# Cross-attention scores: high and low K halves stacked on the partition axis so that one full-depth matmul replaces two, with K/Q evacuation reworked to match, plus a reordered Vector prologue in the self-attention phase

A Trainium2 kernel in raw Bass, reviewed for correctness before it was run.

## The reference

~~~python
import numpy as np
import jax
import jax.numpy as jnp
def _softmax(x, axis=-1):
    return jax.nn.softmax(x, axis=axis)
def _gelu(x):
    return jax.nn.gelu(x, approximate=True)
def _silu(x):
    return jax.nn.silu(x)
def _sigmoid(x):
    return jax.nn.sigmoid(x)
def _layernorm(x, axis=-1, eps=1e-05):
    m = jnp.mean(x, axis=axis, keepdims=True)
    v = jnp.var(x, axis=axis, keepdims=True)
    return (x - m) / jnp.sqrt(v + eps)
def _scatter_add(tgt, idx, src, axis=0):
    return tgt.at[idx].add(src)
def _segment_sum(src, seg, n):
    return jax.ops.segment_sum(src, seg, n)
kernel_name = 'mk_perceiver_d1_seqx_r4_3a2d67'
def setup_inputs(seed: int=0):
    np.random.seed(seed)
    _w = jnp.asarray
    def _rec_inputs():
        import jax
        import jax.numpy as jnp
        _rk = jax.random.key(seed)
        x = -0.0002928 + 1 * jax.random.normal(jax.random.fold_in(_rk, 1), (64, 64, 256), jnp.float32)
        _lenS = 64 - jax.random.randint(jax.random.fold_in(_rk, 7), (64,), 0, max(1, 64 // 4) + 1, jnp.int32)
        _lenS2 = 256 - jax.random.randint(jax.random.fold_in(_rk, 8), (64,), 0, max(1, 256 // 4) + 1, jnp.int32)
        _ctx_1024P = jax.random.normal(jax.random.fold_in(_rk, 11), (64, 16, 256), jnp.float32)
        _ctx_1024c = jax.random.dirichlet(jax.random.fold_in(_rk, 511), 0.3 * jnp.ones((16,), jnp.float32), (64, 256))
        _ctx_1024t = jnp.einsum('bsk,bkd->bsd', _ctx_1024c, _ctx_1024P)
        _ctx_1024t = _ctx_1024t * jax.lax.rsqrt(jnp.mean(jnp.square(_ctx_1024t)) + 1e-12) * 0.953939
        ctx_1024 = -1.39393e-06 + 0.999914 * (_ctx_1024t + 0.3 * jax.random.normal(jax.random.fold_in(_rk, 611), (64, 256, 256), jnp.float32))
        return (x, ctx_1024)
    x, ctx_1024 = _rec_inputs()
    def _L0_xattn_setup():
        import jax, jax.numpy as jnp
        import numpy as np
        D_MODEL = 256
        N_HEADS = 16
        D_KEYS = D_MODEL // N_HEADS
        key = jax.random.key(seed)
        ks = jax.random.split(key, 11)
        B, L, S = (2, 512, 512)
        inp = {'queries': jax.random.normal(ks[0], (B, L, D_MODEL), dtype=jnp.float32), 'keys': jax.random.normal(ks[1], (B, S, D_MODEL), dtype=jnp.float32), 'values': jax.random.normal(ks[2], (B, S, D_MODEL), dtype=jnp.float32), 'Wq': jax.random.normal(ks[3], (D_MODEL, D_MODEL), dtype=jnp.float32) / np.sqrt(D_MODEL), 'bq': jax.random.normal(ks[4], (D_MODEL,), dtype=jnp.float32) / np.sqrt(D_MODEL), 'Wk': jax.random.normal(ks[5], (D_MODEL, D_MODEL), dtype=jnp.float32) / np.sqrt(D_MODEL), 'bk': jax.random.normal(ks[6], (D_MODEL,), dtype=jnp.float32) / np.sqrt(D_MODEL), 'Wv': jax.random.normal(ks[7], (D_MODEL, D_MODEL), dtype=jnp.float32) / np.sqrt(D_MODEL), 'bv': jax.random.normal(ks[8], (D_MODEL,), dtype=jnp.float32) / np.sqrt(D_MODEL), 'Wo': jax.random.normal(ks[9], (D_MODEL, D_MODEL), dtype=jnp.float32) / np.sqrt(D_MODEL), 'bo': jax.random.normal(ks[10], (D_MODEL,), dtype=jnp.float32) / np.sqrt(D_MODEL)}
        return inp
    _L0_xattn_all = _L0_xattn_setup()
    _L0_xattn_in = {k: v for k, v in _L0_xattn_all.items() if k in ('Wq', 'bq', 'Wk', 'bk', 'Wv', 'bv', 'Wo', 'bo')}
    del _L0_xattn_all
    def _L0_attn_setup():
        import jax, jax.numpy as jnp
        import numpy as np
        D_MODEL = 256
        N_HEADS = 16
        D_HEAD = D_MODEL // N_HEADS
        key = jax.random.key(seed)
        ks = jax.random.split(key, 5)
        s = 0.02
        return {'x': jax.random.normal(ks[0], (4, 512, D_MODEL), dtype=jnp.float32), 'w_qkv': jax.random.normal(ks[1], (D_MODEL, 3 * D_MODEL), dtype=jnp.float32) * s, 'b_qkv': jnp.zeros((3 * D_MODEL,), dtype=jnp.float32), 'w_out': jax.random.normal(ks[2], (D_MODEL, D_MODEL), dtype=jnp.float32) * s, 'b_out': jnp.zeros((D_MODEL,), dtype=jnp.float32)}
    _L0_attn_all = _L0_attn_setup()
    _L0_attn_in = {k: v for k, v in _L0_attn_all.items() if k in ('w_qkv', 'b_qkv', 'w_out', 'b_out')}
    del _L0_attn_all
    def _L0_ffn_setup():
        import jax, jax.numpy as jnp
        import numpy as np
        HIDDEN = 256
        INNER = 1024
        def _weight_quant(w):
            scale = 1.0 / jnp.clip(jnp.mean(jnp.abs(w)), 1e-05)
            wq = jnp.clip(jnp.round(w * scale), -1.0, 1.0) / scale
            return w + jax.lax.stop_gradient(wq - w)
        def _act_quant(x):
            scale = 127.0 / jnp.clip(jnp.max(jnp.abs(x), axis=-1, keepdims=True), 1e-05)
            xq = jnp.clip(jnp.round(x * scale), -128.0, 127.0) / scale
            return x + jax.lax.stop_gradient(xq - x)
        def _bitlinear(x, w):
            return jnp.einsum('bsi,oi->bso', _act_quant(x), _weight_quant(w))
        key = jax.random.key(seed)
        k0, k1, k2, k3 = jax.random.split(key, 4)
        x = jax.random.normal(k0, (4, 512, HIDDEN), dtype=jnp.float32)
        w_gate = jax.random.normal(k1, (INNER, HIDDEN), dtype=jnp.float32) / np.sqrt(HIDDEN)
        w_up = jax.random.normal(k2, (INNER, HIDDEN), dtype=jnp.float32) / np.sqrt(HIDDEN)
        w_down = jax.random.normal(k3, (HIDDEN, INNER), dtype=jnp.float32) / np.sqrt(INNER)
        return {'x': x, 'w_gate': w_gate, 'w_up': w_up, 'w_down': w_down}
    _L0_ffn_all = _L0_ffn_setup()
    _L0_ffn_in = {k: v for k, v in _L0_ffn_all.items() if k in ('w_gate', 'w_up', 'w_down')}
    del _L0_ffn_all
    return {'x': x, 'ctx_1024': ctx_1024, 'L0_xattn_Wq': _L0_xattn_in['Wq'], 'L0_xattn_bq': _L0_xattn_in['bq'], 'L0_xattn_Wk': _L0_xattn_in['Wk'], 'L0_xattn_bk': _L0_xattn_in['bk'], 'L0_xattn_Wv': _L0_xattn_in['Wv'], 'L0_xattn_bv': _L0_xattn_in['bv'], 'L0_xattn_Wo': _L0_xattn_in['Wo'], 'L0_xattn_bo': _L0_xattn_in['bo'], 'L0_attn_w_qkv': _L0_attn_in['w_qkv'], 'L0_attn_b_qkv': _L0_attn_in['b_qkv'], 'L0_attn_w_out': _L0_attn_in['w_out'], 'L0_attn_b_out': _L0_attn_in['b_out'], 'L0_ffn_w_gate': _L0_ffn_in['w_gate'], 'L0_ffn_w_up': _L0_ffn_in['w_up'], 'L0_ffn_w_down': _L0_ffn_in['w_down']}
def reference(x, ctx_1024, L0_xattn_Wq, L0_xattn_bq, L0_xattn_Wk, L0_xattn_bk, L0_xattn_Wv, L0_xattn_bv, L0_xattn_Wo, L0_xattn_bo, L0_attn_w_qkv, L0_attn_b_qkv, L0_attn_w_out, L0_attn_b_out, L0_ffn_w_gate, L0_ffn_w_up, L0_ffn_w_down):
    import jax
    import jax.numpy as jnp
    def _L0_xattn_ref(queries, keys, values, Wq, bq, Wk, bk, Wv, bv, Wo, bo):
        import jax, jax.numpy as jnp
        import numpy as np
        D_MODEL = 256
        N_HEADS = 16
        D_KEYS = D_MODEL // N_HEADS
        B, L, _ = queries.shape
        S = keys.shape[1]
        H, E = (N_HEADS, D_KEYS)
        scale = E ** (-0.5)
        q = (queries @ Wq.T + bq).reshape(B, L, H, E)
        k = (keys @ Wk.T + bk).reshape(B, S, H, E)
        v = (values @ Wv.T + bv).reshape(B, S, H, E)
        scores = jnp.einsum('blhe,bshe->bhls', q, k)
        attn = jax.nn.softmax(scores * scale, axis=-1)
        out = jnp.einsum('bhls,bshe->blhe', attn, v).reshape(B, L, H * E)
        return out @ Wo.T + bo
    def _L0_attn_ref(x, w_qkv, b_qkv, w_out, b_out):
        import jax, jax.numpy as jnp
        import numpy as np
        D_MODEL = 256
        N_HEADS = 16
        D_HEAD = D_MODEL // N_HEADS
        B, T, C = x.shape
        qkv = x @ w_qkv + b_qkv
        q, k, v = jnp.split(qkv, 3, axis=-1)
        def heads(t):
            return t.reshape(B, T, N_HEADS, D_HEAD).transpose(0, 2, 1, 3)
        q, k, v = (heads(q), heads(k), heads(v))
        att = jnp.einsum('bhqd,bhkd->bhqk', q, k) / jnp.sqrt(jnp.float32(D_HEAD))
        causal = jnp.tril(jnp.ones((T, T), dtype=bool))
        att = jnp.where(causal, att, -jnp.inf)
        att = jax.nn.softmax(att, axis=-1)
        y = jnp.einsum('bhqk,bhkd->bhqd', att, v)
        y = y.transpose(0, 2, 1, 3).reshape(B, T, C)
        return y @ w_out + b_out
    def _L0_ffn_ref(x, w_gate, w_up, w_down):
        import jax, jax.numpy as jnp
        import numpy as np
        HIDDEN = 256
        INNER = 1024
        def _weight_quant(w):
            scale = 1.0 / jnp.clip(jnp.mean(jnp.abs(w)), 1e-05)
            wq = jnp.clip(jnp.round(w * scale), -1.0, 1.0) / scale
            return w + jax.lax.stop_gradient(wq - w)
        def _act_quant(x):
            scale = 127.0 / jnp.clip(jnp.max(jnp.abs(x), axis=-1, keepdims=True), 1e-05)
            xq = jnp.clip(jnp.round(x * scale), -128.0, 127.0) / scale
            return x + jax.lax.stop_gradient(xq - x)
        def _bitlinear(x, w):
            return jnp.einsum('bsi,oi->bso', _act_quant(x), _weight_quant(w))
        gate = jax.nn.silu(_bitlinear(x, w_gate))
        up = _bitlinear(x, w_up)
        return _bitlinear(gate * up, w_down)
    x = x + _L0_xattn_ref(_layernorm(x, axis=-1), ctx_1024, ctx_1024, L0_xattn_Wq, L0_xattn_bq, L0_xattn_Wk, L0_xattn_bk, L0_xattn_Wv, L0_xattn_bv, L0_xattn_Wo, L0_xattn_bo)
    x = x + _L0_attn_ref(_layernorm(x, axis=-1), L0_attn_w_qkv, L0_attn_b_qkv, L0_attn_w_out, L0_attn_b_out)
    x = x + _L0_ffn_ref(_layernorm(x, axis=-1), L0_ffn_w_gate, L0_ffn_w_up, L0_ffn_w_down)
    return x
_drawn_inputs = setup_inputs
def setup_inputs(seed=0):
    import zlib
    import numpy as np
    out = dict(_drawn_inputs(seed))
    spreads = {'L0_attn_b_qkv': (0.0, 0.287), 'L0_attn_b_out': (0.0, 0.1)}
    factors = {'L0_xattn_bq': 4.361, 'L0_xattn_bk': 8.0}
    for name, (base, spread) in spreads.items():
        noise = np.random.default_rng([zlib.crc32(name.encode()), seed]).standard_normal(out[name].shape)
        drawn = base * np.exp(spread * noise) if base else spread * noise
        out[name] = jnp.asarray(drawn.astype(out[name].dtype))
    for name, factor in factors.items():
        out[name] = (out[name] * factor).astype(out[name].dtype)
    return out
~~~

## The kernel before

This version passed the check below.

Parts that the change does not touch are left out, as marked.

~~~python
import concourse.bass as bass
from concourse import mybir
from contextlib import ExitStack
F32 = mybir.dt.float32
BF16 = mybir.dt.bfloat16
F32R = mybir.dt.float32r
ALU = mybir.AluOpType
ACT = mybir.ActivationFunctionType
AX = mybir.AxisListType
P = 128
L = 64
S = 256
D = 256
H = 16
E = D // H
KT = D // P
PAIRS = H // 2
INNER = 1024
IT = INNER // P
EPS = 1e-5
ROUND = 12582912.0
def block_kernel(nc, x, ctx_t, wq, bq, wk, bk, wv, bv, wo, bo, w_qkv, b_qk, b_v2, w_out, b_out,
                 w_gate, w_up, w_down, ident, q_mask, q_mask8, o_mask, i_mask, h_mask, causal, out):
    B = x.shape[0]
    NT = B * L // P
# ... lines 26 to 29 left out
    with ctx:
        def sb(name, shape, dt=F32):
            return ctx.enter_context(nc.sbuf_tensor(name, shape, dt))
        def sem(name):
            return ctx.enter_context(nc.semaphore(name))
        psum = ctx.enter_context(nc.psum_tensor("psum", [P, 8, 512], F32))
# ... lines 36 to 50 left out
        bq_sb = sb("bq_sb", [P, KT])
        bk_sb = sb("bk_sb", [P, KT])
        bv_sb = sb("bv_sb", [P, D])
        bo_sb = sb("bo_sb", [P, D])
        wqkv_sb = sb("wqkv_sb", [P, KT, 3 * D])
        bqk_sb = sb("bqk_sb", [P, 2 * KT])
        bv2_sb = sb("bv2_sb", [P, D])
        wout_sb = sb("wout_sb", [P, KT, D])
        bout_sb = sb("bout_sb", [P, D])
        x_all = sb("x_all", [P, NT, D])
        stat = sb("stat", [P, 6])
        mv = sb("mv", [P, 2])
        vare = sb("vare", [P, 1])
        rstd = sb("rstd", [P, 1])
        xn = sb("xn", [P, D])
        x_sb = sb("x_sb", [P, D])
        c_sb = [sb(f"c_sb{s}", [P, KT, S]) for s in range(2)]
        ch = [sb(f"ch{s}", [P, KT, S], F32R) for s in range(2)]
        cl = [sb(f"cl{s}", [P, KT, S], F32R) for s in range(2)]
        xnT = sb("xnT", [P, KT, P])
        qh, ql = sb("qh", [P, KT, P], F32R), sb("ql", [P, KT, P], F32R)
        qbh = [sb(f"qbh{s}", [P, KT, 4, L], F32R) for s in range(2)]
        qbl = [sb(f"qbl{s}", [P, KT, 4, L], F32R) for s in range(2)]
        kh_sb, kl_sb = sb("kh_sb", [P, KT, S], F32R), sb("kl_sb", [P, KT, S], F32R)
        v_sb = [sb(f"v_sb{s}", [P, 2, D]) for s in range(2)]
        nmax = sb("nmax", [P, PAIRS])
        rsum = sb("rsum", [P, PAIRS])
        rinv = sb("rinv", [P, PAIRS])
        probs = sb("probs", [P, PAIRS, S])
        probsT = sb("probsT", [P, PAIRS, 2, P])
        rm = sb("rm", [P, KT, P])
        r_sb = sb("r_sb", [P, KT, 2, L])
        o_prod = sb("o_prod", [P, KT, 2, L])
        oT = sb("oT", [P, KT, P])
        qkT = [sb(f"qkT{s}", [P, 2 * KT, P]) for s in range(2)]
        qbd8 = [sb(f"qbd8{s}", [P, KT, 8, P]) for s in range(2)]
        v2b = [sb(f"v2b{s}", [P, D]) for s in range(2)]
        v2 = sb("v2", [P, 2, D])
        id_b = sb("id_b", [P, P], BF16)
# ... lines 90 to 124 left out
        def on_all(b):
            return b.rearrange("(a n) -> a n", a=1).to_broadcast([P, D])
        k_of = lambda w: w.rearrange("(k p) o -> p k o", p=P)
        SET1 = [(wq_sb[:], k_of(wq)), (bq_sb[:], bq), (id_sb[:], ident),
                (wk_sb[:], k_of(wk)), (bk_sb[:], bk), (qm_sb[:], q_mask),
                (wv_sb[:], k_of(wv)), (bv_sb[:], on_all(bv)), (om_sb[:], o_mask), (hm_sb[:], h_mask),
                (wo_sb[:], k_of(wo)), (bo_sb[:], on_all(bo))]
# ... lines 132 to 134 left out
                (ca_sb[:], causal)]
        SET3 = [(w_raw[0][:].rearrange("p (k n) -> p k n", k=KT), k_of(w_gate)),
                (w_raw[1][:].rearrange("p (k n) -> p k n", k=KT), k_of(w_up)),
                (w_raw[2][:].rearrange("p (k n) -> p k n", k=IT), k_of(w_down))]
        x_in = sem("x_in")
        c_in = [sem(f"c_in{s}") for s in range(2)]
        stats = sem("stats")
        rstd_done = sem("rstd_done")
        xn_done = sem("xn_done")
        xb_done = sem("xb_done")
        xt_mm = sem("xt_mm")
        xt_ev = sem("xt_ev")
        q_mm = sem("q_mm")
        q_ev = sem("q_ev")
        ql_ev = sem("ql_ev")
        qbd_done = sem("qbd_done")
        ch_done = sem("ch_done")
        cl_done = sem("cl_done")
        k_mm = sem("k_mm")
        k_ev = sem("k_ev")
        kl_ev = sem("kl_ev")
        w_split = sem("w_split")
        v_mm = sem("v_mm")
        v_ev = sem("v_ev")
        s_mm = sem("s_mm")
        max_done = sem("max_done")
        exp_done = sem("exp_done")
        inv_done = sem("inv_done")
        rm_done = sem("rm_done")
        r_mm = sem("r_mm")
        r_ev = sem("r_ev")
        t_mm = sem("t_mm")
        pt_dve = sem("pt_dve")
        pt_act = sem("pt_act")
        pv_mm = sem("pv_mm")
        op_done = sem("op_done")
        o_ev = sem("o_ev")
        y_mm = sem("y_mm")
        y_ev = sem("y_ev")
        kp, vp, op, mp = bank[0], bank[1], bank[2], bank[3]
        sp = bank[4:8]
        k_ps = kp.rearrange("p (m s) -> p m s", m=KT)
        v_ps = vp.rearrange("p (m s) -> p m s", m=2)
        o_ps = op[:, 0:KT * P].rearrange("p (m h q) -> p m h q", m=KT, h=2)
        r_ps = kp[:, 0:D].rearrange("p (k t) -> p k t", k=KT)
        xt_ps = mp[:, 0:D].rearrange("p (k t) -> p k t", k=KT)
        q_ps = mp[:, D:2 * D].rearrange("p (m t) -> p m t", m=KT)
        y_ps = mp[:, 0:D]
        rows = lambda g: slice(64 * (g % 2), 64 * (g % 2) + 64)
        def pe_xt(pe, t):
            pe.wait_ge(xn_done, t + 1)
            if not isinstance(t, int) or t > 1:
                pe.wait_ge(y_ev, t - 1)
            for k in range(KT):
                last = nc.tensor.transpose(xt_ps[:, k, :], xn[:, k * P:(k + 1) * P], id_sb[:])
            last.then_inc(xt_mm, 1)
        def pe_q(pe, t):
            pe.wait_ge(xt_ev, t + 1)
            for m in range(KT):
                for k in range(KT):
                    last = nc.tensor.matmul(q_ps[:, m, :], wq_sb[:, k, m * P:(m + 1) * P],
                                            xnT[:, k, :], start=k == 0, stop=k == KT - 1)
            last.then_inc(q_mm, 1)
        def pe_k(pe, t, s):
            b = t * 2 + s
            pe.wait_ge(ch_done, b + 1)
            pe.wait_ge(cl_done, b + 1)
            pe.wait_ge(kl_ev, b * 2)
            if not isinstance(t, int) or t > 0:
                pe.wait_ge(r_ev, b - 1)
            for m in range(KT):
                cols = slice(m * P, (m + 1) * P)
                for n, (w, c) in enumerate(((wkh, ch), (wkh, cl), (wkl, ch))):
                    for k in range(KT):
                        last = nc.tensor.matmul(k_ps[:, m, :], w[:, k, cols], c[s][:, k, :],
                                                start=n + k == 0, stop=n == 2 and k == KT - 1)
            last.then_inc(k_mm, 1)
        def pe_v(pe, t, s):
            b = t * 2 + s
            pe.wait_ge(ch_done, b + 1)
            pe.wait_ge(cl_done, b + 1)
            pe.wait_ge(v_ev, b)
            for kh in range(2):
                keys = slice(kh * P, (kh + 1) * P)
                for n, (c, w) in enumerate(((ch, wvh), (ch, wvl), (cl, wvh))):
                    for k in range(KT):
                        last = nc.tensor.matmul(v_ps[:, kh, :], c[s][:, k, keys], w[:, k, :],
                                                start=n + k == 0, stop=n == 2 and k == KT - 1)
            last.then_inc(v_mm, 1)
        def pe_scores(pe, t, s):
            b = t * 2 + s
            pe.wait_ge(k_ev, b * 2 + 2)
            pe.wait_ge(kl_ev, b * 2 + 2)
            pe.wait_ge(qbd_done, b * 2 + 2)
            for g in range(4):
                m = g // 2
                if not isinstance(b, int) or b > 0:
                    pe.wait_ge((pt_dve, pt_act)[g % 2], b * 2 + m - 1)
                for u in range(2):
                    for n, (q, k) in enumerate(((qbh, kh_sb), (qbh, kl_sb), (qbl, kh_sb))):
                        last = nc.tensor.matmul(
                            sp[g][:, u * S:(u + 1) * S],
                            q[s][rows(g), m, 2 * u:2 * u + 2, :].rearrange("p a q -> p (a q)"),
                            k[rows(g), m, :], start=n == 0, stop=n == 2)
                last.then_inc(s_mm, 1)
        def pe_transpose(pe, t, s):
            b = t * 2 + s
            for g in range(4):
                pe.wait_ge(exp_done, b * 8 + 2 * g + 2)
                for u in range(2):
                    for kh in range(2):
                        c = (2 * u + kh) * P
                        last = nc.tensor.transpose(sp[g][:, c:c + P],
                                                   probs[:, 2 * g + u, kh * P:(kh + 1) * P], id_sb[:])
                last.then_inc(t_mm, 1)
        def pe_r(pe, t, s, last_one=False):
            b = t * 2 + s
            pe.wait_ge(rm_done, b + 1)
            if not last_one:
                pe.wait_ge(kl_ev, b * 2 + 4)
            for m in range(KT):
                last = nc.tensor.transpose(r_ps[:, m, :], rm[:, m, :], id_sb[:])
            last.then_inc(r_mm, 1)
        def pe_pv(pe, t, s):
            b = t * 2 + s
            pe.wait_ge(v_ev, b + 1)
            pe.wait_ge(o_ev, b)
            for m in range(KT):
                pe.wait_ge(pt_dve, b * 2 + m + 1)
                pe.wait_ge(pt_act, b * 2 + m + 1)
                for kh in range(2):
                    for c in range(4):
                        j = 4 * m + c
                        last = nc.tensor.matmul(op[32 * c:32 * c + 32, m * P:(m + 1) * P],
                                                v_sb[s][:, kh, 32 * j:32 * j + 32],
                                                probsT[:, j, kh, :], start=kh == 0, stop=kh == 1)
            last.then_inc(pv_mm, 1)
        def pe_out(pe, t, last_tile):
            pe.wait_ge(o_ev, t * 2 + 2)
            pe.wait_ge(ql_ev, t * 2 + (2 if last_tile else 4))
            for k in range(KT):
                last = nc.tensor.matmul(y_ps, oT[:, k, :], wo_sb[:, k, :],
                                        start=k == 0, stop=k == KT - 1)
            last.then_inc(y_mm, 1)
        def dve_stats(v, t, src, arrived=None):
            if arrived is not None:
                v.wait_ge(arrived[0], arrived[1])
            v.wait_ge(stats_s[0], t * 3)
# ... lines 283 to 286 left out
            v.wait_ge(stats_s[0], t * 3 + 2)
            v.wait_ge(rstd_s[0], t)
            nc.vector.tensor_scalar(vare[:], mv[:, 1:2], EPS, None, ALU.add).then_inc(stats_s[0], 1)
        stats_s, xn_s, rstd_s = [stats], [xn_done], [rstd_done]
        def dve_xn(v, t, src, free, per_tile=1):
            v.wait_ge(rstd_s[0], t + 1)
            v.wait_ge(free, t * per_tile)
            nc.vector.tensor_scalar(xn[:], src, mv[:, 0:1], rstd[:, 0:1],
                                    ALU.subtract, ALU.mult).then_inc(xn_s[0], 1)
        def dve_v(v, t, s):
            v.wait_ge(v_mm, t * 2 + s + 1)
            nc.vector.tensor_tensor(v_sb[s][:], v_ps, bv_sb[:].unsqueeze(1).to_broadcast([P, 2, D]),
                                    ALU.add).then_inc(v_ev, 1)
        def dve_k(v, t, s):
            b = t * 2 + s
            v.wait_ge(k_ev, b * 2 + 2)
            for m in range(KT):
                nc.vector.scalar_tensor_tensor(kl_sb[:, m, :], k_ps[:, m, :], bk_sb[:, m:m + 1],
                                               kh_sb[:, m, :].bitcast(F32), ALU.add,
                                               ALU.subtract).then_inc(kl_ev, 1)
        def dve_q(v, t):
            v.wait_ge(qbd_done, t * 4)
            v.wait_ge(q_ev, t * 2 + 2)
            for m in range(KT):
                nc.vector.scalar_tensor_tensor(ql[:, m, :], q_ps[:, m, :], bq_sb[:, m:m + 1],
                                               qh[:, m, :].bitcast(F32), ALU.add,
                                               ALU.subtract).then_inc(ql_ev, 1)
        def dve_pt(v, t, s):
            b = t * 2 + s
            for g in (0, 2):
                v.wait_ge(t_mm, b * 4 + g + 1)
                nc.vector.tensor_copy(probsT[:, 2 * g:2 * g + 2, :, :].rearrange("p a b c -> p (a b c)"),
                                      sp[g]).then_inc(pt_dve, 1)
        def dve_inverse(v, t, s):
            b = t * 2 + s
            v.wait_ge(exp_done, b * 8 + 8)
            v.wait_ge(rm_done, b)
            nc.vector.reciprocal(rinv[:], rsum[:]).then_inc(inv_done, 1)
        def dve_o(v, t, s):
            b = t * 2 + s
            v.wait_ge(pv_mm, b + 1)
            v.wait_ge(r_ev, b + 1)
            v.wait_ge(o_ev, b)
            nc.vector.tensor_tensor(o_prod[:], o_ps, r_sb[:], ALU.mult).then_inc(op_done, 1)
            v.wait_ge(op_done, b + 1)
            nc.vector.tensor_tensor(oT[:, :, s * L:(s + 1) * L], o_prod[:, :, 0, :],
                                    o_prod[:, :, 1, :], ALU.add).then_inc(o_ev, 1)
        def dve_y(v, t):
            v.wait_ge(y_mm, t + 1)
            v.wait_ge(xb_done, t + 1)
            r = x_all[:, bass.ds(t, 1), :].rearrange("p a d -> p (a d)")
            nc.vector.tensor_tensor(r, y_ps, r, ALU.add).then_inc(y_ev, 1)
        def dve_max(v, t, s):
            b = t * 2 + s
            for g in range(4):
                v.wait_ge(s_mm, b * 4 + g + 1)
                nc.vector.tensor_reduce(nmax[:, 2 * g:2 * g + 2],
                                        sp[g].rearrange("p (u s) -> p u s", u=2), AX.X, ALU.max,
                                        negate=True).then_inc(max_done, 1)
        def act_xt(a, t):
            a.wait_ge(xt_mm, t + 1)
            nc.scalar.activation(xnT[:], xt_ps, ACT.Copy).then_inc(xt_ev, 1)
        def act_q(a, t):
            a.wait_ge(q_mm, t + 1)
            a.wait_ge(qbd_done, t * 4)
            a.wait_ge(ql_ev, t * 2)
            for m in range(KT):
                nc.scalar.activation(qh[:, m, :], q_ps[:, m, :], ACT.Identity,
                                     bias=bq_sb[:, m:m + 1]).then_inc(q_ev, 1)
        def act_c(a, t, s):
            a.wait_ge(c_in[s], (t + 1) * 16)
            if not isinstance(t, int) or t > 0:
                a.wait_ge(v_mm, t * 2 + s - 1)
                a.wait_ge(k_mm, t * 2 + s - 1)
            nc.scalar.activation(ch[s][:], c_sb[s][:], ACT.Copy).then_inc(ch_done, 1)
        def act_k(a, t, s):
            a.wait_ge(k_mm, t * 2 + s + 1)
            for m in range(KT):
                nc.scalar.activation(kh_sb[:, m, :], k_ps[:, m, :], ACT.Identity,
                                     bias=bk_sb[:, m:m + 1]).then_inc(k_ev, 1)
        def act_pt(a, t, s):
            b = t * 2 + s
            for g in (1, 3):
                a.wait_ge(t_mm, b * 4 + g + 1)
                nc.scalar.activation(probsT[:, 2 * g:2 * g + 2, :, :].rearrange("p a b c -> p (a b c)"),
                                     sp[g], ACT.Copy).then_inc(pt_act, 1)
        def act_r(a, t, s):
            b = t * 2 + s
            a.wait_ge(r_mm, b + 1)
            a.wait_ge(op_done, b)
            nc.scalar.activation(r_sb[:].rearrange("p m h q -> p m (h q)"), r_ps,
                                 ACT.Copy).then_inc(r_ev, 1)
        def act_exp(a, t, s, before=None):
            b = t * 2 + s
            a.wait_ge(inv_done, b)
            for g in range(4):
                if g == 3 and before is not None:
                    act_r(a, *before)
                a.wait_ge(max_done, b * 4 + g + 1)
                for u in range(2):
                    j = 2 * g + u
                    nc.scalar.activation(probs[:, j, :], sp[g][:, u * S:(u + 1) * S], ACT.Exp,
                                         bias=nmax[:, j:j + 1],
                                         accum_out=rsum[:, j:j + 1]).then_inc(exp_done, 1)
        def pool_rstd(p, t):
            p.wait_ge(stats_s[0], t * 3 + 3)
            p.wait_ge(xn_s[0], t)
            nc.gpsimd.tensor_tensor(rstd[:], vare[:], minus_half[:], ALU.pow).then_inc(rstd_s[0], 1)
        def pool_xb(p, t):
            p.wait_ge(x_in, (t + 1) * 16)
            nc.gpsimd.tensor_tensor(x_all[:, bass.ds(t, 1), :].rearrange("p a d -> p (a d)"),
                                    x_sb[:], bo_sb[:], ALU.add).then_inc(xb_done, 1)
        def pool_qbd(p, t, s):
            if not isinstance(t, int) or t > 0:
                p.wait_ge(s_mm, t * 8 + 4 * s - 4)
            for q, qb, ready in ((qh, qbh, q_ev), (ql, qbl, ql_ev)):
                p.wait_ge(ready, t * 2 + 2)
                nc.gpsimd.tensor_tensor(
                    qb[s][:], q[:, :, s * L:(s + 1) * L].bitcast(F32).unsqueeze(2)
                    .to_broadcast([P, KT, 4, L]),
                    qm_sb[:].unsqueeze(1).unsqueeze(3).to_broadcast([P, KT, 4, L]),
                    ALU.mult).then_inc(qbd_done, 1)
        def pool_c(p, t, s):
            p.wait_ge(ch_done, t * 2 + s + 1)
            nc.gpsimd.tensor_tensor(cl[s][:], c_sb[s][:], ch[s][:].bitcast(F32),
                                    ALU.subtract).then_inc(cl_done, 1)
        def pool_rm(p, t, s):
            b = t * 2 + s
            p.wait_ge(inv_done, b + 1)
            p.wait_ge(r_mm, b)
            nc.gpsimd.tensor_tensor(rm[:].rearrange("p m (c e) -> p (m c) e", c=4),
                                    rinv[:].unsqueeze(2).to_broadcast([P, PAIRS, 2 * E]),
                                    hm_sb[:].unsqueeze(1).to_broadcast([P, PAIRS, 2 * E]),
                                    ALU.mult).then_inc(rm_done, 1)
        with nc.Block() as block:
            @block.sync
            def _(sp_):
# ... lines 424 to 432 left out
                with sp_.Fori(0, NT - 1) as t:
# ... lines 434 to 437 left out
                    for s in range(2):
                        sp_.wait_ge(ch_done, t * 2 + s + 1)
                        sp_.wait_ge(cl_done, t * 2 + s + 1)
                        sp_.dma_start(c_sb[s][:], c_v[bass.ds(t + 1, 1), s].rearrange(
                            "a p k s -> (a p) k s")).then_inc(c_in[s], 16)
            @block.tensor
            def _(pe):
                pe.wait_ge(w1_in, 16 * len(SET1))
# ... lines 446 to 451 left out
                def body(t, first, last):
# ... lines 453 to 470 left out
                    pe_pv(pe, t, 1)
                body(0, True, False)
                with pe.Fori(1, NT - 1) as t:
                    body(t, False, False)
                body(NT - 1, False, True)
                pe_out(pe, NT - 1, True)
            @block.vector
            def _(v):
                nc.vector.memset(minus_half[:], -0.5).then_inc(const_set, 1)
                nc.vector.memset(ones[:], 1.0).then_inc(const_set, 1)
                dve_stats(v, 0, x_sb[:], (x_in, 16))
                dve_xn(v, 0, x_sb[:], xt_mm)
                v.wait_ge(w1_in, 16 * len(SET1))
                for n, (w, h, l) in enumerate(((wk_sb, wkh, wkl), (wv_sb, wvh, wvl))):
                    nc.vector.tensor_copy(h[:], w[:]).then_inc(w_split, 1)
                    v.wait_ge(w_split, 2 * n + 1)
                    nc.vector.tensor_tensor(l[:], w[:], h[:].bitcast(F32),
                                            ALU.subtract).then_inc(w_split, 1)
                dve_q(v, 0)
                dve_k(v, 0, 0)
                dve_v(v, 0, 0)
                dve_max(v, 0, 0)
                def body(t, first, last):
                    if not first:
                        dve_o(v, t - 1, 1)
                    if not last:
                        dve_stats(v, t + 1, x_sb[:], (x_in, (t + 2) * 16))
                    dve_inverse(v, t, 0)
                    if not last:
                        dve_xn(v, t + 1, x_sb[:], xt_mm)
                    dve_v(v, t, 1)
                    dve_k(v, t, 1)
# ... lines 503 to 513 left out
                    if not last:
                        dve_max(v, t + 1, 0)
                body(0, True, False)
                with v.Fori(1, NT - 1) as t:
                    body(t, False, False)
                body(NT - 1, False, True)
                dve_o(v, NT - 1, 1)
                dve_y(v, NT - 1)
            @block.scalar
            def _(a):
# ... lines 524 to 546 left out
                with a.Fori(1, NT - 1) as t:
                    body(t, False)
                body(NT - 1, True)
                act_r(a, NT - 1, 1)
            @block.gpsimd
# ... lines 552 to 629 left out
        def pe_wsum(pe, t):
            pe.wait_ge(wabs_done, 3)
            pe.wait_ge(o2_ev, t * 2)
            nc.tensor.matmul(ws_ps, ones[:], w_abs[:], start=True, stop=True).then_inc(wsum_mm, 1)
        def dve_wscale(v):
            v.wait_ge(wsum_mm, 1)
# ... lines 636 to 643 left out
        def dve_wternary(v, i):
# ... lines 645 to 648 left out
            for n in range(2):
                half = slice(n * INNER, (n + 1) * INNER)
                nc.vector.tensor_scalar(wb[i][:, half], w_raw[i][:, half], -ROUND, None,
                                        ALU.add).then_inc(wq_step, 1)
        def pe_xt2(pe, t):
            pe.wait_ge(xn2_done, t + 1)
            pe.wait_ge(v2b_done, t)
            for k in range(KT):
                last = nc.tensor.transpose(xq_ps[:, k, :], xn[:, k * P:(k + 1) * P], id_sb[:])
            last.then_inc(xt2_mm, 1)
        def pe_qkv2(pe, t):
            pe.wait_ge(xt2_ev, t + 1)
# ... lines 661 to 666 left out
            for k in range(KT):
                last = nc.tensor.matmul(v2_ps, xnT[:, k, :], wqkv_sb[:, k, 2 * D:3 * D],
                                        start=k == 0, stop=k == KT - 1)
            last.then_inc(v2_mm, 1)
        def pe_scores2(pe, t, par):
# ... lines 672 to 674 left out
            for m in range(KT):
                nc.tensor.matmul(sc_ps[m], id_b[:], ca_b[:].rearrange("p a b -> p (a b)"),
                                 start=True, stop=False)
                for hl in range(8):
                    for i in range(2):
                        c = ((hl // 2) * 2 + i) * L
                        last = nc.tensor.matmul(
                            sc_ps[m][L * (hl % 2):L * (hl % 2) + L, c:c + L],
                            qbd8[par][:, m, hl, i * L:(i + 1) * L],
# ... lines 684 to 686 left out
        def pe_transpose2(pe, t):
            pe.wait_ge(norm2_done, t + 1)
            for m in range(KT):
                for c in range(4):
                    last = nc.tensor.transpose(
                        pt_ps[m][:, c * P:(c + 1) * P],
                        sc[:, 8 * m + 2 * c:8 * m + 2 * c + 2, :].rearrange("p a b -> p (a b)"),
                        id_sb[:])
                last.then_inc(t2_mm, 1)
        def pe_pv2(pe, t):
# ... lines 697 to 699 left out
            for m in range(KT):
                pe.wait_ge(pt2_ev, t * 2 + m + 1)
                for i in range(2):
                    for c in range(4):
                        j = 4 * m + c
                        last = nc.tensor.matmul(o2_ps[i][32 * c:32 * c + 32, m * P:(m + 1) * P],
                                                v2[:, i, 32 * j:32 * j + 32], p2T[:, j, :],
                                                start=True, stop=True)
            last.then_inc(pv2_mm, 1)
        def pe_out2(pe, t):
            pe.wait_ge(o2_ev, t * 2 + 2)
            for k in range(KT):
                last = nc.tensor.matmul(y2_ps, oT2[:, k, :], wout_sb[:, k, :],
                                        start=k == 0, stop=k == KT - 1)
            last.then_inc(y2_mm, 1)
# ... lines 715 to 718 left out
        def dve_sub2(v, t):
            v.wait_ge(max2_done, t + 1)
            v.wait_ge(t2_mm, t * 2)
            nc.vector.tensor_tensor(sc[:], both, nmax2[:].unsqueeze(2).to_broadcast([P, 16, L]),
                                    ALU.subtract).then_inc(sub_done, 1)
        def dve_sum2(v, t):
            v.wait_ge(exp2_done, t + 1)
            nc.vector.tensor_reduce(rsum2[:], sc[:], AX.X, ALU.add).then_inc(sum2_done, 1)
            v.wait_ge(sum2_done, t + 1)
            nc.vector.reciprocal(rinv2[:], rsum2[:]).then_inc(inv2_done, 1)
        def dve_o2(v, t):
            v.wait_ge(pv2_mm, t + 1)
            for i in range(2):
# ... lines 732 to 736 left out
                nc.vector.scalar_tensor_tensor(oT2[:, :, i * L:(i + 1) * L], ps[:, :, 1, :],
                                               om_sb[:, 1:2], o_half2[:], ALU.mult,
                                               ALU.add).then_inc(o2_ev, 1)
        def dve_y2(v, t):
            v.wait_ge(y2_mm, t + 1)
            v.wait_ge(xb2_done, t + 1)
            nc.vector.tensor_tensor(at(t), y2_ps, at(t), ALU.add).then_inc(y2_ev, 1)
        def dve_v2(v, t, par):
            v.wait_ge(v2_mm, t + 1)
            if not isinstance(t, int) or t > 1:
                v.wait_ge(v2_ev, t * 2 - 2)
            nc.vector.tensor_tensor(v2b[par][:], v2_ps, bv2_sb[:], ALU.add).then_inc(v2b_done, 1)
        def act_xt2(a, t):
            a.wait_ge(xt2_mm, t + 1)
            nc.scalar.activation(xnT[:], xq_ps, ACT.Copy).then_inc(xt2_ev, 1)
        def act_qk(a, t, par):
# ... lines 753 to 755 left out
            for m in range(2 * KT):
                nc.scalar.activation(qkT[par][:, m, :], qk_ps[:, m, :], ACT.Identity,
                                     bias=bqk_sb[:, m:m + 1]).then_inc(qk_ev, 1)
        def act_v2(a, t, par):
            a.wait_ge(v2b_done, t + 1)
# ... lines 761 to 773 left out
        def pool_qbd8(p, t, par):
            for m in range(KT):
                p.wait_ge(qk_ev, t * 4 + m + 1)
                nc.gpsimd.tensor_tensor(
                    qbd8[par][:, m], qkT[par][:, m, :].unsqueeze(1).to_broadcast([P, 8, P]),
                    qm8_sb[:].unsqueeze(2).to_broadcast([P, 8, P]), ALU.mult).then_inc(qbd8_pool, 1)
        def pool_norm2(p, t):
            p.wait_ge(inv2_done, t + 1)
            nc.gpsimd.tensor_tensor(sc[:], sc[:], rinv2[:].unsqueeze(2).to_broadcast([P, 16, L]),
                                    ALU.mult).then_inc(norm2_done, 1)
        def pool_xb2(p, t):
            p.wait_ge(xn2_done, t + 1)
            nc.gpsimd.tensor_tensor(at(t), at(t), bout_sb[:], ALU.add).then_inc(xb2_done, 1)
        with nc.Block() as block:
            @block.tensor
            def _(pe):
                pe.wait_ge(w2_in, 16 * len(SET2))
# ... lines 791 to 796 left out
                pe_scores2(pe, 0, 0)
                def body(t, par, first=False, ahead3=True, ahead2=True, ahead1=True, wsum=False):
                    if ahead2:
                        pe_qkv2(pe, t + 2)
# ... lines 801 to 811 left out
                    pe_pv2(pe, t)
                body(0, 0, first=True)
                body(1, 1)
                with pe.Fori(1, NT // 2 - 2) as n:
                    body(n * 2, 0)
                    body(n * 2 + 1, 1)
                body(NT - 4, 0, wsum=True)
                body(NT - 3, 1, ahead3=False)
                body(NT - 2, 0, ahead3=False, ahead2=False)
                body(NT - 1, 1, ahead3=False, ahead2=False, ahead1=False)
                pe_out2(pe, NT - 1)
            @block.vector
            def _(v):
                v.wait_ge(w2_in, 16 * len(SET2))
                nc.vector.tensor_copy(id_b[:], id_sb[:]).then_inc(b_set, 1)
                nc.vector.tensor_copy(ca_b[:], ca_sb[:].unsqueeze(1).to_broadcast([P, 8, L]))\
                  .then_inc(b_set, 1)
                for t in range(2):
                    dve_stats(v, t, at(t))
                    dve_xn(v, t, at(t), xt2_mm)
                    dve_v2(v, t, t)
                dve_stats(v, 2, at(2))
                dve_xn(v, 2, at(2), xt2_mm)
                dve_max2(v, 0)
                dve_sub2(v, 0)
                def body(t, par, first=False, ahead3=True, ahead2=True, ahead1=True,
                         scale=False, ternary=None):
                    if ahead3:
                        dve_stats(v, t + 3, at(t + 3))
                    dve_sum2(v, t)
                    if ahead3:
                        dve_xn(v, t + 3, at(t + 3), xt2_mm)
                    if ahead2:
                        dve_v2(v, t + 2, par)
                    if scale:
                        dve_wscale(v)
                    if ternary is not None:
                        dve_wternary(v, ternary)
                    if ahead1:
# ... lines 851 to 855 left out
                    dve_o2(v, t)
                body(0, 0, first=True)
                body(1, 1)
                with v.Fori(1, NT // 2 - 2) as n:
                    body(n * 2, 0)
                    body(n * 2 + 1, 1)
                body(NT - 4, 0, scale=True)
                body(NT - 3, 1, ahead3=False, ternary=0)
                body(NT - 2, 0, ahead3=False, ahead2=False, ternary=1)
# ... lines 865 to 867 left out
            def _(a):
# ... lines 869 to 874 left out
                act_exp2(a, 0)
                def body(t, par, ahead3=True, ahead2=True, ahead1=True, sums=(), rounded=None):
                    if ahead2:
                        act_qk(a, t + 2, par)
                    for i in sums:
                        act_wabs(a, i)
                    if rounded is not None:
                        act_wround(a, rounded)
                    act_pt2(a, t)
# ... lines 884 to 898 left out
            def _(p):
# ... lines 900 to 907 left out
                pool_xb2(p, 2)
                def body(t, par, ahead3=True, ahead2=True):
                    if ahead3:
                        pool_rstd(p, t + 3)
# ... lines 912 to 952 left out
        def dve_scale_x(v, t):
            v.wait_ge(xn3_done, t + 1)
            nc.vector.tensor_reduce(amax[:], xn[:], AX.X, ALU.max,
                                    apply_absolute_value=True).then_inc(aq, 1)
            v.wait_ge(aq, t * 3 + 1)
            nc.vector.tensor_scalar(amaxc[:], amax[:], EPS, 1.0 / 127.0, ALU.max,
# ... lines 959 to 972 left out
        def dve_hmax(v, t, par):
            v.wait_ge(hid_done, t * 2 + 2)
            nc.vector.tensor_reduce(hmax[:], hid[par], AX.X, ALU.max,
                                    apply_absolute_value=True).then_inc(hqs, 1)
        def dve_scale_h(v, t):
            v.wait_ge(hqs, t * 3 + 1)
# ... lines 979 to 993 left out
        def dve_fin(v, t, par):
# ... lines 995 to 997 left out
            nc.vector.scalar_tensor_tensor(y_sb[par][:], d_ps, fd[par][:, 0:1], at(t), ALU.mult,
                                           ALU.add).then_inc(fin_done, 1)
        def act_scale_x(a, t):
            a.wait_ge(aq, t * 3 + 3)
# ... lines 1002 to 1004 left out
        def act_xqt(a, t):
            a.wait_ge(xqt_mm, t + 1)
            a.wait_ge(up_mm, t * 2)
            nc.scalar.activation(xqT[:], xqt_ps, ACT.Copy, bias=-ROUND).then_inc(xqt_ev, 1)
        def act_silu_up(a, t, par):
            a.wait_ge(fgu_done, t + 1)
# ... lines 1011 to 1032 left out
        def act_ht(a, t):
            for n in range(2):
                a.wait_ge(ht_mm, t * 2 + n + 1)
                a.wait_ge(down_mm, t)
                nc.scalar.activation(hqT[:, 4 * n:4 * n + 4, :].rearrange("p a b -> p (a b)"),
                                     h_ps[n], ACT.Copy, bias=-ROUND).then_inc(ht_ev, 1)
        def pe_xq(pe, t):
            pe.wait_ge(xq_done, t + 1)
# ... lines 1041 to 1073 left out
        with nc.Block() as block:
# ... lines 1075 to 1084 left out
            def _(pe):
# ... lines 1086 to 1088 left out
                pe_xq(pe, 1)
                def body(t, ahead2=True, ahead1=True):
                    if ahead1:
                        pe_gate_up(pe, t + 1)
# ... lines 1093 to 1108 left out
            def _(v):
                v.wait_ge(y2_ev, NT)
                for t in range(3):
# ... lines 1112 to 1116 left out
                    dve_clip_x(v, t)
                def body(t, par, ahead3=True, ahead2=True):
                    dve_hmax(v, t, par)
                    if ahead3:
# ... lines 1121 to 1145 left out
            def _(a):
# ... lines 1147 to 1151 left out
                act_scale_x(a, 2)
                def body(t, par, ahead3=True, ahead2=True, ahead1=True):
                    if ahead1:
                        act_silu_up(a, t + 1, 1 - par)
# ... lines 1156 to 1173 left out
            def _(p):
                for t in range(3):
                    pool_rstd(p, t)
                pool_hid(p, 0, 0)
                def body(t, par, ahead3=True, ahead1=True):
                    if ahead3:
                        pool_rstd(p, t + 3)
# ... lines 1181 to 1190 left out
_NAMES = ["x", "ctx_t", "wq", "bq", "wk", "bk", "wv", "bv", "wo", "bo", "w_qkv", "b_qk", "b_v2", "w_out",
          "b_out", "w_gate", "w_up", "w_down", "ident", "q_mask", "q_mask8", "o_mask", "i_mask",
          "h_mask", "causal"]
def kernel(**inputs):
# ... lines 1195 to 1218 left out
    for name, v in zip(_NAMES, laid):
        v = np.ascontiguousarray(v)
        arrays[f"in_{name}"] = v
        args.append(nc.dram_tensor(f"in_{name}", v.shape, mybir.dt.from_np(v.dtype),
                                   kind="ExternalInput").ap())
    out = nc.dram_tensor("out", a["x"].shape, F32, kind="ExternalOutput").ap()
# ... lines 1225 to 1228 left out
~~~

## The change

Each 64-row score group used three half-depth F32R matmuls: qh·kh, qh·kl and ql·kh. The change stores kh and kl of one half on the two halves of `kx[hb]` and duplicates that half of qh into `qd[hb]`, so a single 128-row matmul yields qh·(kh+kl), followed by a 64-row matmul for ql·kh. K evacuation is cut into four pieces per batch so that the Vector engine can start each low part as soon as its high part exists. In the second phase, the next tile's layernorm is moved ahead of the V evacuation in the Vector prologue.

~~~diff
--- before.py
+++ after.py
@@ -68,11 +68,12 @@
         ch = [sb(f"ch{s}", [P, KT, S], F32R) for s in range(2)]
         cl = [sb(f"cl{s}", [P, KT, S], F32R) for s in range(2)]
         xnT = sb("xnT", [P, KT, P])
         qh, ql = sb("qh", [P, KT, P], F32R), sb("ql", [P, KT, P], F32R)
-        qbh = [sb(f"qbh{s}", [P, KT, 4, L], F32R) for s in range(2)]
+        qd = [sb(f"qd{hb}", [P, KT, P], F32R) for hb in range(2)]
+        qbh = [[sb(f"qbh{s}{hb}", [P, KT, 4, L], F32R) for hb in range(2)] for s in range(2)]
         qbl = [sb(f"qbl{s}", [P, KT, 4, L], F32R) for s in range(2)]
-        kh_sb, kl_sb = sb("kh_sb", [P, KT, S], F32R), sb("kl_sb", [P, KT, S], F32R)
+        kx = [sb(f"kx{hb}", [P, KT, S], F32R) for hb in range(2)]
         v_sb = [sb(f"v_sb{s}", [P, 2, D]) for s in range(2)]
         nmax = sb("nmax", [P, PAIRS])
         rsum = sb("rsum", [P, PAIRS])
         rinv = sb("rinv", [P, PAIRS])
@@ -146,8 +147,9 @@
         xt_ev = sem("xt_ev")
         q_mm = sem("q_mm")
         q_ev = sem("q_ev")
         ql_ev = sem("ql_ev")
+        qd_done = sem("qd_done")
         qbd_done = sem("qbd_done")
         ch_done = sem("ch_done")
         cl_done = sem("cl_done")
         k_mm = sem("k_mm")
@@ -179,9 +181,10 @@
         r_ps = kp[:, 0:D].rearrange("p (k t) -> p k t", k=KT)
         xt_ps = mp[:, 0:D].rearrange("p (k t) -> p k t", k=KT)
         q_ps = mp[:, D:2 * D].rearrange("p (m t) -> p m t", m=KT)
         y_ps = mp[:, 0:D]
-        rows = lambda g: slice(64 * (g % 2), 64 * (g % 2) + 64)
+        half = lambda hb: slice(64 * hb, 64 * hb + 64)
+        rows = lambda g: half(g % 2)
         def pe_xt(pe, t):
             pe.wait_ge(xn_done, t + 1)
             if not isinstance(t, int) or t > 1:
                 pe.wait_ge(y_ev, t - 1)
@@ -198,9 +201,9 @@
         def pe_k(pe, t, s):
             b = t * 2 + s
             pe.wait_ge(ch_done, b + 1)
             pe.wait_ge(cl_done, b + 1)
-            pe.wait_ge(kl_ev, b * 2)
+            pe.wait_ge(kl_ev, b * 4)
             if not isinstance(t, int) or t > 0:
                 pe.wait_ge(r_ev, b - 1)
             for m in range(KT):
                 cols = slice(m * P, (m + 1) * P)
@@ -222,21 +225,23 @@
                                                 start=n + k == 0, stop=n == 2 and k == KT - 1)
             last.then_inc(v_mm, 1)
         def pe_scores(pe, t, s):
             b = t * 2 + s
-            pe.wait_ge(k_ev, b * 2 + 2)
-            pe.wait_ge(kl_ev, b * 2 + 2)
-            pe.wait_ge(qbd_done, b * 2 + 2)
+            pe.wait_ge(k_ev, b * 4 + 4)
+            pe.wait_ge(kl_ev, b * 4 + 4)
+            pe.wait_ge(qbd_done, b * 3 + 3)
             for g in range(4):
                 m = g // 2
                 if not isinstance(b, int) or b > 0:
                     pe.wait_ge((pt_dve, pt_act)[g % 2], b * 2 + m - 1)
                 for u in range(2):
-                    for n, (q, k) in enumerate(((qbh, kh_sb), (qbh, kl_sb), (qbl, kh_sb))):
-                        last = nc.tensor.matmul(
-                            sp[g][:, u * S:(u + 1) * S],
-                            q[s][rows(g), m, 2 * u:2 * u + 2, :].rearrange("p a q -> p (a q)"),
-                            k[rows(g), m, :], start=n == 0, stop=n == 2)
+                    heads = slice(2 * u, 2 * u + 2)
+                    out_s = sp[g][:, u * S:(u + 1) * S]
+                    nc.tensor.matmul(out_s, qbh[s][g % 2][:, m, heads, :].rearrange("p a q -> p (a q)"),
+                                     kx[g % 2][:, m, :], start=True, stop=False)
+                    last = nc.tensor.matmul(
+                        out_s, qbl[s][rows(g), m, heads, :].rearrange("p a q -> p (a q)"),
+                        kx[g % 2][rows(g), m, :], start=False, stop=True)
                 last.then_inc(s_mm, 1)
         def pe_transpose(pe, t, s):
             b = t * 2 + s
             for g in range(4):
@@ -250,9 +255,9 @@
         def pe_r(pe, t, s, last_one=False):
             b = t * 2 + s
             pe.wait_ge(rm_done, b + 1)
             if not last_one:
-                pe.wait_ge(kl_ev, b * 2 + 4)
+                pe.wait_ge(kl_ev, b * 4 + 8)
             for m in range(KT):
                 last = nc.tensor.transpose(r_ps[:, m, :], rm[:, m, :], id_sb[:])
             last.then_inc(r_mm, 1)
         def pe_pv(pe, t, s):
@@ -298,20 +303,26 @@
             nc.vector.tensor_tensor(v_sb[s][:], v_ps, bv_sb[:].unsqueeze(1).to_broadcast([P, 2, D]),
                                     ALU.add).then_inc(v_ev, 1)
         def dve_k(v, t, s):
             b = t * 2 + s
-            v.wait_ge(k_ev, b * 2 + 2)
             for m in range(KT):
-                nc.vector.scalar_tensor_tensor(kl_sb[:, m, :], k_ps[:, m, :], bk_sb[:, m:m + 1],
-                                               kh_sb[:, m, :].bitcast(F32), ALU.add,
-                                               ALU.subtract).then_inc(kl_ev, 1)
+                for hb in range(2):
+                    v.wait_ge(k_ev, b * 4 + 2 * m + hb + 1)
+                    nc.vector.scalar_tensor_tensor(
+                        kx[hb][half(1 - hb), m, :], k_ps[half(hb), m, :], bk_sb[half(hb), m:m + 1],
+                        kx[hb][half(hb), m, :].bitcast(F32), ALU.add,
+                        ALU.subtract).then_inc(kl_ev, 1)
         def dve_q(v, t):
-            v.wait_ge(qbd_done, t * 4)
+            v.wait_ge(qbd_done, t * 6)
             v.wait_ge(q_ev, t * 2 + 2)
             for m in range(KT):
                 nc.vector.scalar_tensor_tensor(ql[:, m, :], q_ps[:, m, :], bq_sb[:, m:m + 1],
                                                qh[:, m, :].bitcast(F32), ALU.add,
                                                ALU.subtract).then_inc(ql_ev, 1)
+            for hb in range(2):
+                for to in range(2):
+                    nc.vector.tensor_copy(qd[hb][half(to)], qh[half(hb)].bitcast(F32))\
+                      .then_inc(qd_done, 1)
         def dve_pt(v, t, s):
             b = t * 2 + s
             for g in (0, 2):
                 v.wait_ge(t_mm, b * 4 + g + 1)
@@ -347,9 +358,9 @@
             a.wait_ge(xt_mm, t + 1)
             nc.scalar.activation(xnT[:], xt_ps, ACT.Copy).then_inc(xt_ev, 1)
         def act_q(a, t):
             a.wait_ge(q_mm, t + 1)
-            a.wait_ge(qbd_done, t * 4)
+            a.wait_ge(qd_done, t * 4)
             a.wait_ge(ql_ev, t * 2)
             for m in range(KT):
                 nc.scalar.activation(qh[:, m, :], q_ps[:, m, :], ACT.Identity,
                                      bias=bq_sb[:, m:m + 1]).then_inc(q_ev, 1)
@@ -361,10 +372,11 @@
             nc.scalar.activation(ch[s][:], c_sb[s][:], ACT.Copy).then_inc(ch_done, 1)
         def act_k(a, t, s):
             a.wait_ge(k_mm, t * 2 + s + 1)
             for m in range(KT):
-                nc.scalar.activation(kh_sb[:, m, :], k_ps[:, m, :], ACT.Identity,
-                                     bias=bk_sb[:, m:m + 1]).then_inc(k_ev, 1)
+                for hb in range(2):
+                    nc.scalar.activation(kx[hb][half(hb), m, :], k_ps[half(hb), m, :], ACT.Identity,
+                                         bias=bk_sb[half(hb), m:m + 1]).then_inc(k_ev, 1)
         def act_pt(a, t, s):
             b = t * 2 + s
             for g in (1, 3):
                 a.wait_ge(t_mm, b * 4 + g + 1)
@@ -398,12 +410,13 @@
                                     x_sb[:], bo_sb[:], ALU.add).then_inc(xb_done, 1)
         def pool_qbd(p, t, s):
             if not isinstance(t, int) or t > 0:
                 p.wait_ge(s_mm, t * 8 + 4 * s - 4)
-            for q, qb, ready in ((qh, qbh, q_ev), (ql, qbl, ql_ev)):
-                p.wait_ge(ready, t * 2 + 2)
+            for q, qb, ready, count in ((qd[0], qbh[s][0], qd_done, 2), (qd[1], qbh[s][1], qd_done, 4),
+                                        (ql, qbl[s], ql_ev, 2)):
+                p.wait_ge(ready, t * (2 if ready is ql_ev else 4) + count)
                 nc.gpsimd.tensor_tensor(
-                    qb[s][:], q[:, :, s * L:(s + 1) * L].bitcast(F32).unsqueeze(2)
+                    qb[:], q[:, :, s * L:(s + 1) * L].bitcast(F32).unsqueeze(2)
                     .to_broadcast([P, KT, 4, L]),
                     qm_sb[:].unsqueeze(1).unsqueeze(3).to_broadcast([P, KT, 4, L]),
                     ALU.mult).then_inc(qbd_done, 1)
         def pool_c(p, t, s):
@@ -825,14 +838,13 @@
                 v.wait_ge(w2_in, 16 * len(SET2))
                 nc.vector.tensor_copy(id_b[:], id_sb[:]).then_inc(b_set, 1)
                 nc.vector.tensor_copy(ca_b[:], ca_sb[:].unsqueeze(1).to_broadcast([P, 8, L]))\
                   .then_inc(b_set, 1)
-                for t in range(2):
+                for t in range(3):
                     dve_stats(v, t, at(t))
                     dve_xn(v, t, at(t), xt2_mm)
-                    dve_v2(v, t, t)
-                dve_stats(v, 2, at(2))
-                dve_xn(v, 2, at(2), xt2_mm)
+                    if t > 0:
+                        dve_v2(v, t - 1, t - 1)
                 dve_max2(v, 0)
                 dve_sub2(v, 0)
                 def body(t, par, first=False, ahead3=True, ahead2=True, ahead1=True,
                          scale=False, ternary=None):
~~~

## The check

The check is the build for the chip, then a run in the instruction-level simulator with its race detector on. The run must end, and the outputs must be finite and agree with the reference within bounds. The ways it can end:

A. it passes
B. a data race: two accesses to the same memory (SBUF, PSUM or DRAM) that nothing orders, a PSUM bank conflict among them
C. a semaphore race: a wait that different increments can meet, or an increment or clear that is not ordered with a wait and can change what the wait sees
D. deadlock or hang: instructions wait on each other for ever, whether the build finds the cycle, the simulator stops, or the run times out
E. NaN or inf turns up in an output or on the way
F. wrong values: finite, but they differ from the reference by more than the check allows
G. a read of memory that was never written or still holds another tile's data, or an access out of bounds
H. the build refuses the kernel: no space, an operand or instruction that the hardware rules do not allow, or a check of the builder such as low-precision accumulation
I. the chip stops the program with an error

## The review, before the run

**PSUM bank 0, K evacuation (least trust).** `k_ps` is all of `kp`: 2 × 256 fp32 = one 2 KiB bank, with m=0 and m=1 in the same bank.

- Before, `v.wait_ge(k_ev, b * 2 + 2)` held every Vector read until both Scalar reads were finished.
- Now `v.wait_ge(k_ev, b * 4 + 2 * m + hb + 1)` releases a Vector read after its own piece only.
- `act_k` waits once, on `k_mm`, and then issues (m0,h0), (m0,h1), (m1,h0), (m1,h1) with no wait on `kl_ev`.
- Vector (m0,h0) beside Scalar (m0,h1) touches partitions 0-63 against 64-127, which are different quadrants.
- Nothing keeps Scalar (m1,h0) from running beside Vector (m0,h0). Both read partitions 0-63 of bank 0. Vector (m0,h1) against Scalar (m1,h1) is the same on 64-127.

By the cycle table, a Scalar piece takes about (172+256)/1.2 ≈ 357 ns and a Vector piece about (120+256)/0.96 ≈ 392 ns. If Vector is idle, its first piece runs from about 357 to 749 ns plus semaphore latency. Scalar's third piece starts near 714 ns, so they overlap.

The Trainium skill's PSUM page says two engines on one bank and quadrant collide even when both only read, and even at disjoint columns. All other visible sharing of a bank is closed by a full wait: `dve_q` on `q_ev`, `act_exp` on `max_done`, `pe_out` on `ql_ev`. The doubt is whether the detector counts a read against a read.

**kx contents and reuse.** `kx[hb]` holds kh on `half(hb)` and kl on `half(1 - hb)`, so all 128 rows are written each batch. PE waits `k_ev >= 4b+4` and `kl_ev >= 4b+4`. Overwriting is guarded by `k_mm`, as it was for the old `kh_sb`. `pe_r` waits 4b+8 = 4(b+1)+4, which is correct.

**Q path.** `dve_q` adds four `qd_done` per tile. Pool waits 4t+2 for `qd[0]`, 4t+4 for `qd[1]` and 2t+2 on `ql_ev`. `qbd_done` rises by 3 per batch and 6 per tile, matching `b * 3 + 3` and `t * 6`. `qh` is now read only by Vector, and `act_q` waits `qd_done >= 4t` and `ql_ev >= 2t`. `qbh[s]` is reused after `s_mm >= 8t+4s-4`, the end of scores (t-1, s). Safe.

**Arithmetic.** The mask has four heads per 64 rows and was already used for both halves, so it fits the duplicated copy. The sum is qh·kh + qh·kl + ql·kh, as before. The first matmul starts the group and the 64-row matmul accumulates over the same 128 × 256 output. Dtypes stay F32R, and the copy of an already rounded `qh` loses nothing.

**Operand rules.** The low-part op reads PSUM, `bk_sb` and `kx` at one start partition and writes the other half; starts are 0 or 64 with 64 partitions. Its SBUF inputs share a quadrant. PE operands have equal starts.

**Space.** `qd` adds 2 KiB and `qbh` 4 KiB per partition; `kx` replaces `kh_sb`/`kl_sb` evenly. Visible tensors do not suggest an overflow, but some allocations are not shown.

**Phase-two prologue.** The order is now xn0, xn1, v2(0), xn2, v2(1). `pe_xt2(1)` needs `v2b_done >= 1`, and v2(0) needs only tile 0's QKV. xn2 needs `xt2_mm >= 2`, available after v2(0). v2(1) needs tile 1's QKV, not `pe_xt2(2)`. No cycle found in the visible code.

**Deadlock and semaphores.** Each changed semaphore has one incrementing engine, no clears, and at most 256 counts over 64 batches.

Chances: A 37%, B 49%, C 1%, D 3%, E 1%, F 3%, G 1%, H 4%, I 1%.

Forecast: B.

## The result

The version failed with a data race.

~~~text
PsumBankConflict: PSUM bank conflict (core 0): DVE READ(psum) and the earlier Activation READ(psum) both use PSUM bank 0, partitions 0-31, and nothing orders them: the earlier instruction is Activation instruction #8 and engine DVE is only synchronized with Activation instructions through #6. Two engines may not access one 2048-byte PSUM bank within the same 32-partition quadrant at the same time, reads included and whether or not their bytes overlap (here partitions 0-63 on Activation and 0-63 on DVE): the bank is one single-ported RAM per partition and the hardware does not arbitrate. On trn2 the NEFF runs to completion and NRT reports TRAINIUM_NC_ERROR_TYPE_PSUM_COLLISION (NRT_EXEC_COMPLETED_WITH_ERR, code 1004), a colliding read can return corrupted data and a colliding Activation or DVE write is mostly dropped; measured for every pairing of a PE write, an Activation read or write and a DVE read or write in one block, clean across quadrants and across banks. Order the two with a semaphore wait, or put them on different banks. (neuron-cc's scheduler fences such pairs, in a pass concourse does not run; Tile serializes the accesses to each PSUM bank.)
Prior Instruction I-1201 : ACT Activation out=[dt.float32r@kx0_set+256:[[512, 64], [1, 256]]] in=[dt.float32@psum_set+256:[[4096, 64], [1, 256]], dt.float32@bk_sb_set+1:[[2, 64], [1, 1]], 1, 0] func=ActivationFunctionType.Identity  update:S[k_ev]++1
Current Instruction I-871 : DVE TensorScalarPtr wait:S[k_ev]>=1 out=[dt.float32r@kx0_set+32768:[[512, 64], [1, 256]]] in=[dt.float32@psum_set:[[4096, 64], [1, 256]], dt.float32@bk_sb_set:[[2, 64], [1, 1]], dt.float32@kx0_set:[[512, 64], [1, 256]]] op0=AluOpType.add reverse0=False op1=AluOpType.subtract reverse1=False apply_transpose=False is_tensor_scalar_addr=False is_scalar_tensor_tensor=True is_tensor_tensor_scan=False negate_second_output=False  update:S[kl_ev]++1
~~~

## The repair

A later version passed the same check. Against the failing version:

~~~diff
--- before.py
+++ after.py
@@ -298,21 +298,21 @@
             v.wait_ge(free, t * per_tile)
             nc.vector.tensor_scalar(xn[:], src, mv[:, 0:1], rstd[:, 0:1],
                                     ALU.subtract, ALU.mult).then_inc(xn_s[0], 1)
         def dve_v(v, t, s):
             v.wait_ge(v_mm, t * 2 + s + 1)
             nc.vector.tensor_tensor(v_sb[s][:], v_ps, bv_sb[:].unsqueeze(1).to_broadcast([P, 2, D]),
                                     ALU.add).then_inc(v_ev, 1)
         def dve_k(v, t, s):
             b = t * 2 + s
-            for m in range(KT):
-                for hb in range(2):
-                    v.wait_ge(k_ev, b * 4 + 2 * m + hb + 1)
+            for hb in range(2):
+                v.wait_ge(k_ev, b * 4 + 2 * hb + 2)
+                for m in range(KT):
                     nc.vector.scalar_tensor_tensor(
                         kx[hb][half(1 - hb), m, :], k_ps[half(hb), m, :], bk_sb[half(hb), m:m + 1],
                         kx[hb][half(hb), m, :].bitcast(F32), ALU.add,
                         ALU.subtract).then_inc(kl_ev, 1)
         def dve_q(v, t):
             v.wait_ge(qbd_done, t * 6)
             v.wait_ge(q_ev, t * 2 + 2)
             for m in range(KT):
                 nc.vector.scalar_tensor_tensor(ql[:, m, :], q_ps[:, m, :], bq_sb[:, m:m + 1],
@@ -366,20 +366,20 @@
                                      bias=bq_sb[:, m:m + 1]).then_inc(q_ev, 1)
         def act_c(a, t, s):
             a.wait_ge(c_in[s], (t + 1) * 16)
             if not isinstance(t, int) or t > 0:
                 a.wait_ge(v_mm, t * 2 + s - 1)
                 a.wait_ge(k_mm, t * 2 + s - 1)
             nc.scalar.activation(ch[s][:], c_sb[s][:], ACT.Copy).then_inc(ch_done, 1)
         def act_k(a, t, s):
             a.wait_ge(k_mm, t * 2 + s + 1)
-            for m in range(KT):
-                for hb in range(2):
+            for hb in range(2):
+                for m in range(KT):
                     nc.scalar.activation(kx[hb][half(hb), m, :], k_ps[half(hb), m, :], ACT.Identity,
                                          bias=bk_sb[half(hb), m:m + 1]).then_inc(k_ev, 1)
         def act_pt(a, t, s):
             b = t * 2 + s
             for g in (1, 3):
                 a.wait_ge(t_mm, b * 4 + g + 1)
                 nc.scalar.activation(probsT[:, 2 * g:2 * g + 2, :, :].rearrange("p a b c -> p (a b c)"),
                                      sp[g], ACT.Copy).then_inc(pt_act, 1)
         def act_r(a, t, s):
~~~

## Which parts matter

Each of these was run through the same check:

- only the part of the repair at lines 307 to 309 (from `for m in range(KT):`) of the failing version: failed with a data race, as before
- only the part of the repair at lines 375 to 376 (from `for m in range(KT):`) of the failing version: failed with a data race, as before

## Why

The fault is in how `act_k` and `dve_k` share PSUM bank 0. `k_ps` is all of `kp`, which is `bank[0]`: two blocks of 256 fp32 fill one 2 KiB bank, so m=0 and m=1 lie in the same bank.

In the failing version Scalar waits once, on `k_mm`, and then issues four reads in the order (m0,h0), (m0,h1), (m1,h0), (m1,h1). Each raises `k_ev` by one. Vector reads the same four pieces, and each read waits only for the pieces up to and including its own: `v.wait_ge(k_ev, b * 4 + 2 * m + hb + 1)`.

For b=0, m=0, hb=0 that wait is `k_ev>=1`, the wait printed on I-871. The first Scalar piece satisfies it, and this is the message's "only synchronized with Activation instructions through #6". Counting on from #6, #7 is (m0,h1) and #8 is (m1,h0).

The printed operands agree. I-1201 reads `psum_set+256` over 64 partitions and writes `kx0_set+256`, which is m=1, h0. I-871 reads `psum_set` over 64 partitions, which is m=0, h0. Both use bank 0, partitions 0-63, at disjoint columns, and nothing orders them. That is the conflict.

The next pair has the same gap: Vector (m0,h1) waits for a count of 2, and Scalar (m1,h1) on partitions 64-127 is still free to run. The message reports only the first pair.

The version before the change was safe because of `v.wait_ge(k_ev, b * 2 + 2)`, placed before the loop. It held every Vector read until both Scalar reads had finished. The finer waits kept the data dependence, each low part after its high part, and dropped the ordering on the bank.

The repair swaps the loops in both functions so that the half is outermost.

- Scalar now issues (h0,m0), (h0,m1), (h1,m0), (h1,m1).
- Vector waits `b * 4 + 2 * hb + 2` before each half.
- At hb=0 the count is 4b+2, so both Scalar reads of partitions 0-63 are done. The two Scalar reads left are on partitions 64-127, in other quadrants.
- At hb=1 the count is 4b+4, and Scalar has finished its four K reads of the batch.

This orders every pair that shares a quadrant and keeps the overlap of one half with the other. It is a cure and does not merely silence the check.

The two partial runs show that neither swap is enough alone.

- With only the Vector part, Scalar keeps the old order. A count of 2 then means (m0,h0) and (m0,h1). Vector's reads of h0 are still unordered with Scalar (m1,h0), and its second read takes `kx[0]` m=1 before its writer is known to be done.
- With only the Scalar part, a count of 1 leaves Scalar (h0,m1) free beside Vector (m0,h0). A count of 2 no longer covers (h1,m0), whose result Vector (m0,h1) reads.

Both runs failed with a data race. Their messages are not printed, so which pair each one reported first is not settled.

A single `v.wait_ge(k_ev, b * 4 + 4)` before the unchanged Vector loop should also order every pair, at the cost of the overlap (not run).

The repair leaves the stacked `kx`, the `qd` copies, the merged matmul, the `qbd_done` counts and the phase-two prologue unchanged, and the repaired version passed with them. None of them had to change to cure this failure.

## On a chip

It would do harm if the two reads overlap in time: the Trainium skill's PSUM page measured Scalar reads against Vector reads in one bank and quadrant, disjoint columns included, as raising `PSUM_COLLISION` (status 1004), with colliding reads mostly returning wrong data. The waits in the code allow the overlap, and the review's estimate from the cycle table makes it plausible when Vector is idle. No chip run of this kernel is shown.

## The review in hindsight

The review was right, and it named the exact pair the tool reported: "Nothing keeps Scalar (m1,h0) from running beside Vector (m0,h0)." The deciding step was to compare the old wait for both Scalar reads with the new per-piece wait, write out Scalar's issue order, and place each piece by quadrant as well as by address. That also led it to the second pair, on partitions 64-127.

The one real weakness is the weight left on a pass, 37%, for "whether the detector counts a read against a read". The PSUM page, which the review itself cites, counts reads against reads as collisions on the chip. The review also found every other visible sharing of a bank by these two engines closed by a full wait, so the kernel itself keeps to that rule elsewhere.

Its clearance of the semaphore counts, the Q path and the operand rules agrees with the repaired version, which passed with those parts unchanged apart from the `k_ev` waits in `dve_k`.

## What to carry to other kernels

When one wait for a whole evacuation is split into a wait per piece, check again what the old wait ordered besides the data: it may also have kept two engines off one PSUM bank. Write out one engine's issue order and, for each wait of the other, list the accesses not yet known to be finished, those not yet issued included. Any of them in the same bank and 32-partition quadrant that no other wait orders is a conflict, even if both only read and the columns differ. If the pieces are to overlap, let whole quadrants finish first, and change the producer's order and the consumer's waits together.
